# A change to a kernel

A Trainium2 kernel in Tile. Each change is traced through the code before it is run; then its result is given, and at the end why.

## The inputs

From the reference program:

~~~python
kernel_name = 'mk_pixart_seq_d2_seqx_r4_bf32a9'
~~~

The reference program's inputs, by name, type and shape:

~~~text
x: float32 [8, 512, 256]
cond_1024: float32 [8, 256]
ctx_768: float32 [8, 64, 192]
L0_xcond_adaln_w: float32 [2304, 256]
L0_xcond_adaln_b: float32 [2304]
L0_xcond_qn_w: float32 [16]
L0_xcond_qn_b: float32 [16]
L0_xcond_kn_w: float32 [16]
L0_xcond_kn_b: float32 [16]
L0_xcond_ca_in_w: float32 [768, 256]
L0_xcond_ca_in_b: float32 [768]
L0_xcond_ca_out_w: float32 [256, 256]
L0_xcond_ca_out_b: float32 [256]
L0_xcond_cond_w: float32 [256, 192]
L0_xcond_cond_b: float32 [256]
L0_xcond_w1: float32 [1024, 256]
L0_xcond_w3: float32 [1024, 256]
L0_xcond_w2: float32 [256, 1024]
L1_xcond_ln1_w: float32 [256]
L1_xcond_ln1_b: float32 [256]
L1_xcond_g1_w: float32 [256, 256]
L1_xcond_g1_b: float32 [256]
L1_xcond_b1_w: float32 [256, 256]
L1_xcond_b1_b: float32 [256]
L1_xcond_ln2_w: float32 [256]
L1_xcond_ln2_b: float32 [256]
L1_xcond_g2_w: float32 [256, 256]
L1_xcond_g2_b: float32 [256]
L1_xcond_b2_w: float32 [256, 256]
L1_xcond_b2_b: float32 [256]
L1_xcond_sa_wq: float32 [256, 1024]
L1_xcond_sa_wkv: float32 [256, 2048]
L1_xcond_sa_wo: float32 [1024, 256]
L1_xcond_sa_bo: float32 [256]
L1_xcond_ca_lnc_w: float32 [192]
L1_xcond_ca_lnc_b: float32 [192]
L1_xcond_ca_wq: float32 [256, 1024]
L1_xcond_ca_wkv: float32 [192, 2048]
L1_xcond_ca_wo: float32 [1024, 256]
L1_xcond_ca_bo: float32 [256]
L1_xcond_ff_w1: float32 [256, 1024]
L1_xcond_ff_b1: float32 [1024]
L1_xcond_ff_w2: float32 [1024, 256]
L1_xcond_ff_b2: float32 [256]
~~~

## The kernel

This version passes the check below. Parts that the changes do not touch are left out, as marked.

~~~python
from contextlib import ExitStack
import numpy as np
import concourse.bass as bass
import concourse.tile as tile
from concourse import mybir
from concourse.masks import make_identity
from concourse._compat import with_exitstack
F32 = mybir.dt.float32
I32 = mybir.dt.int32
AF = mybir.ActivationFunctionType
ALU = mybir.AluOpType
AX = mybir.AxisListType
ENG = mybir.EngineType
B, N, D, H, T, CD, FF = 8, 512, 256, 16, 64, 192, 1024
P = 128
NT = N // P
EPS0, EPS1 = 1e-6, 1e-5
HD0, HD1 = D // H, 64
DX = D + HD0
NPAIR = H // 2
# ... lines 21 to 29 left out
SH_SA, SC_SA, G_SA, SH_CA, SC_CA, G_CA, SH_FF, SC_FF, G_FF = (i * D for i in range(9))
# ... lines 31 to 34 left out
        self.before, self.after = [], []
def run_blocks(blocks, beside=None):
    beside = dict(beside or {})
    for fn in beside.pop(-1, []):
# ... lines 39 to 41 left out
        for lead, fn in bl.before:
            early.setdefault(max(i - lead, 0), []).append(fn)
        for lag, fn in bl.after:
# ... lines 45 to 47 left out
        for fn in early.get(i, []):
# ... lines 49 to 55 left out
        for fn in (*late.get(i, []), *beside.get(i, [])):
            fn()
        i += 1
def fast_path(ctx: ExitStack, tc: tile.TileContext, a: dict, out: bass.AP):
    nc = tc.nc
    const = ctx.enter_context(tc.tile_pool(name="const", bufs=1))
    xpool = ctx.enter_context(tc.tile_pool(name="xpool", bufs=1))
    small = ctx.enter_context(tc.tile_pool(name="small", bufs=4))
    dram = ctx.enter_context(tc.tile_pool(name="dram", bufs=2, space=bass.MemoryType.DRAM))
    psum = ctx.enter_context(tc.tile_pool(name="psum", bufs=2, space=bass.MemoryType.PSUM))
    turns, extra = [0], []
    def bank_s():
        return psum.tile([P, 2, 512], F32, tag="S", name="ps_S", bufs=2)
    def bank_o():
        return psum.tile([P, 512], F32, tag="O", name="ps_O", bufs=1)
    def bank_d():
        return psum.tile([P, 512], F32, tag="D", name="ps_D", bufs=1)
    def bank_x():
        turns[0] += 1
        n = turns[0] % (2 + len(extra))
        if n < len(extra):
            return extra[n]()
        return psum.tile([P, 512], F32, tag="X", name="ps_X", bufs=2)
    extra.append(bank_d)
    def mm(o, lhsT, rhs, start=True, stop=True):
        nc.tensor.matmul(o, lhsT, rhs, start=start, stop=stop)
    ident = const.tile([P, P], F32, name="ident")
# ... lines 83 to 91 left out
    chk = const.tile([P, 2, 128], F32, name="chk")
# ... lines 93 to 97 left out
    def col(name):
        lo, hi = _COLS[name]
        return cols[:, lo:hi]
    def row(name):
        lo, hi = _ROWS[name]
        return rows[:, lo:hi]
# ... lines 104 to 109 left out
    xs = [xpool.tile([P, NT, D], F32, name=f"x{b}") for b in range(B)]
# ... lines 111 to 122 left out
    ctxzT = const.tile([96, 2, B * T], F32, name="ctxzT")
# ... lines 124 to 127 left out
    def rstd_of(var, n, eps):
        r = small.tile([P, 64], F32, tag="rstd", name="rstd")
        nc.vector.tensor_scalar_add(r[:, :n], var, eps)
        nc.gpsimd.tensor_tensor(r[:, :n], r[:, :n], mhalf[:, :n], ALU.pow)
        return r
    def layernorm(dst, src, eps, parts=NT, width=D):
        st = small.tile([P, NT, 6], F32, tag="st", name="st")
        mv = small.tile([P, NT, 2], F32, tag="mv", name="mv")
        for t in range(parts):
            nc.vector.bn_stats(st[:, t, :], src[:, t, :])
            nc.vector.bn_aggr(mv[:, t, :], st[:, t, :])
        r = rstd_of(mv[:, :parts, 1], parts, eps)
# ... lines 140 to 145 stand in the diff
    w_q0 = keep0.tile([P, 2, D], F32, name="w_q0")
    w_o0 = keep0.tile([P, 2, D], F32, name="w_o0")
    kb0 = keep0.tile([P, 2, B, 2, T], F32, name="kb0")
    vb0 = keep0.tile([P, B, NPAIR, 2, HD0], F32, name="vb0")
    qk_cols = keep0.tile([P, 2], F32, name="qk_cols")
    modd = dram.tile([B, 9 * D], F32, name="modd")
    sa0 = l0.enter_context(ExitStack())
    wk = sa0.enter_context(tc.tile_pool(name="sa0", bufs=2, side="right"))
    hs = [wk.tile([P, NT, H, 32], F32, name=f"h{i}", bufs=1) for i in range(2)]
    sp_stack = ExitStack()
    sp = sp_stack.enter_context(tc.tile_pool(name="setup", bufs=1))
    cT = sp.tile([P, 2, B], F32, name="cT")
    adaw = sp.tile([P, 2, 9 * D], F32, name="adaw")
    scT = sp.tile([P, 2, B], F32, name="scT")
    sc32 = sp.tile([P, 2, 32], F32, name="sc32")
    c32 = sp.tile([P, 2, 32], F32, name="c32")
    sc0 = sp.tile([P, 2, P], F32, name="sc0")
    mod = sp.tile([P, 768], F32, name="mod")
    gb = sp.tile([P, D], F32, name="gb")
    ctxT = sp.tile([96, 2, B * T], F32, name="ctxT")
    condw = sp.tile([96, 2, D], F32, name="condw")
    wk0 = sp.tile([P, 2, D], F32, name="wk0")
# ... lines 168 to 173 stand in the diff
        load_k(ctxT, a["ctxT"], 96)
        load_k(condw, a["cond_wT"], 96)
        for j in range(4):
            nc.sync.dma_start(gb[32 * j : 32 * j + B, :], a["gb_b"][:, D * j : D * j + D].to_broadcast([B, D]))
        nc.sync.dma_start(ctx_in, a["ctx"].rearrange("(t p) d -> p t d", p=P))
# ... lines 179 to 183 left out
        load_k(w_q0, a["wqT"])
        load_k(w_o0, a["woT"])
# ... lines 186 to 194 stand in the diff
    nc.sync.dma_start(cT, a["cT"].rearrange("(k p) b -> p k b", p=P))
    for k in range(2):
        nc.scalar.dma_start(adaw[:, k, 0 : 2 * D], a["adaln_wT"][k * P : (k + 1) * P, 0 : 2 * D])
    for t in range(NT):
        nc.sync.dma_start(xs[0][:, t, :], a["x"][0][t * P : (t + 1) * P, :])
    nc.vector.memset(mod, 0.0)
    nc.vector.memset(gb, 0.0)
    nc.gpsimd.memset(hs[0][:, :, :, HD0 + 1 : 32], 0.0)
    nc.gpsimd.memset(hs[0][:, :, :, HD0 : HD0 + 1], 1.0)
    nc.gpsimd.memset(sc32, 0.0)
    nc.gpsimd.memset(c32, 0.0)
# ... lines 206 to 211 left out
    nc.scalar.activation(scT, cT, AF.Tanh, scale=0.5)
# ... lines 213 to 222 left out
        ps = bank_x()
# ... lines 224 to 230 left out
    def modulation_end():
        ps = bank_x()
# ... lines 233 to 238 left out
    def modulation_columns():
        ps = bank_x()
        for c in range(4):
            nc.tensor.transpose(ps[:, c * P : (c + 1) * P], mod[:, c * P : (c + 1) * P], ident)
# ... lines 243 to 247 left out
    kvT = sp.tile([P, 2, B * T], F32, name="kvT")
    def context0(m):
        ps = bank_x()
        for kc in range(2):
            mm(ps, condw[:, kc, m * P : (m + 1) * P], ctxT[:, kc, :], kc == 0, kc == 1)
        nc.vector.tensor_scalar_add(kvT[:, m, :], ps, col("condb")[:, m : m + 1])
    def keys0(m):
# ... lines 255 to 263 stand in the diff
            mm(ps[:, :D], kvT[:, kc, t * P : (t + 1) * P], wv0[:, kc, :], kc == 0, kc == 1)
        pv = ps[:, :D].rearrange("p (h e d) -> p h e d", e=2, d=HD0)
        bv = row("bv").rearrange("p (h e d) -> p h e d", e=2, d=HD0)
        for i in range(2):
            r = slice(T * i, T * i + T)
# ... lines 269 to 275 stand in the diff
            for j in range(4):
                mm(ps[32 * j : 32 * j + 32, :D], c32[:, k, :], gbw[:, k, D * j : D * j + D], k == 0, k == 1)
        nc.vector.tensor_tensor(gb, ps[:, :D], gb, ALU.add)
    def modulation1_columns():
        ps = bank_x()
        for k in range(2):
            nc.tensor.transpose(ps[:, k * P : (k + 1) * P], gb[:, k * P : (k + 1) * P], ident)
        nc.vector.tensor_copy(gbT.rearrange("p (j k) b -> p k j b", j=4),
                              ps[:, :D].rearrange("p (k j r) -> p k j r", k=2, j=4)[:, :, :, 0:B])
    def modulation1_end():
        for (am, bm, lo, w, wb) in ((a1, b1, 0, "ln1w", "ln1b"), (a2, b2, 4, "ln2w", "ln2b")):
            for k in range(2):
                nc.vector.tensor_scalar(am[:, k, :], gbT[:, lo + k, :], 1.0, col(w)[:, k : k + 1],
                                        ALU.add, ALU.mult)
                nc.vector.tensor_scalar(bm[:, k, :], gbT[:, lo + k, :], 1.0, col(wb)[:, k : k + 1],
# ... lines 291 to 303 stand in the diff
        hT = pool.tile([P, 2, N], F32, tag="hT", name="hT", bufs=bufs)
        for k in range(2):
            ps = bank_x()
            for t in range(NT):
# ... lines 308 to 313 stand in the diff
        return z
    def add_row(b, r):
        nc.gpsimd.tensor_tensor(xs[b], xs[b], r[:, None, :].to_broadcast([P, NT, D]), ALU.add)
    def project_tile(ps, j, lhsT, w, nk, t):
        for k in range(nk):
            mm(ps[:, j * D : (j + 1) * D], lhsT(k)[:, t * P : (t + 1) * P], w[:, k, :], k == 0, k == nk - 1)
    def project_out(qp, lhsT, w, nk, take):
        ps = bank_x()
        for j in range(2):
            project_tile(ps, j, lhsT, w, nk, 2 * qp + j)
        take(qp, ps.rearrange("p (j d) -> p j d", j=2))
    def add_to(b):
        def take(qp, ps):
            x = xs[b][:, 2 * qp : 2 * qp + 2, :]
            nc.vector.tensor_tensor(x, ps, x, ALU.add)
        return take
    def add_gated(pool, b, gate):
        def take(qp, ps):
            tmp = pool.tile([P, 2, D], F32, tag="tmp", name="tmp", bufs=1)
            nc.vector.tensor_tensor(tmp, ps, gate[:, None, :].to_broadcast([P, 2, D]), ALU.mult)
            x = xs[b][:, 2 * qp : 2 * qp + 2, :]
            nc.vector.tensor_tensor(x, x, tmp, ALU.add)
        return take
# ... lines 337 to 341 left out
    def at(i, fn):
        beside.setdefault(max(i, -1), []).append(fn)
    CYCLE = H + 2
    X0, X1 = 9, 13
    def batch1(b):
        s = {}
        base = CYCLE * b
# ... lines 349 to 362 stand in the diff
                                        shift[:, None].to_broadcast([P, NT, H, HD0]), ALU.add)
        def first_modulated(c, par=None):
            lv = parts(s["ln"], c, par)
            n = lv.shape[2]
            hv = s["hv"][:, :, 8 * c : 8 * c + 8] if par is None else s["hv"][:, :, 8 * c + par : 8 * c + 8 : 2]
# ... lines 368 to 370 left out
            nc.vector.tensor_tensor(hv, lv, sh, ALU.add)
# ... lines 372 to 374 left out
        def head_centre(c, par=None):
            hv = s["hv"][:, :, 8 * c : 8 * c + 8] if par is None else s["hv"][:, :, 8 * c + par : 8 * c + 8 : 2]
            sh = [P, NT, hv.shape[2]]
            mean = small.tile(sh, F32, tag=f"mean{sh[2]}", name="mean", bufs=2)
            nc.vector.tensor_reduce(mean, hv, AX.X, ALU.add)
# ... lines 380 to 429 left out
        def group_back(g):
# ... lines 431 to 444 left out
            if g == 3:
                at_, x = s["attn"], xs[b]
                gate = s["bc"][:, None, 2 * D : 3 * D].to_broadcast([P, NT, D])
                nc.gpsimd.tensor_tensor(at_, at_, gate, ALU.mult)
                nc.gpsimd.tensor_tensor(x, x, at_, ALU.add)
        n = 0
        for g in range(4):
            for kt in range(NT):
                while n in (X0, X1):
                    n += 1
                i = base + n
                blocks[i] = block(g, kt)
                if g == 0 and kt == 0:
# ... lines 458 to 464 stand in the diff
                            head_var(0, 0)
                            head_scale(0, 0, nc.vector)
# ... lines 467 to 472 stand in the diff
                        at(1, lambda: head_scale(0, 1))
                        at(2, lambda: first_modulated(1))
# ... lines 475 to 483 stand in the diff
                            at(i - 5, lambda c=c: head_var(c))
# ... lines 485 to 490 left out
                n += 1
# ... lines 492 to 501 stand in the diff
        def turn():
            s["hT"] = transposed(wk2, s["z"], b, modT[:, 2:4, :], modT[:, 0:2, :])
        def queries(c):
            ps = bank_x()
            for k in range(2):
                mm(ps, w_q0[:, k, c * P : (c + 1) * P], s["hT"][:, k, :], k == 0, k == 1)
            s[c] = q = wk2.tile([P, N], F32, tag="q0", name="q0", bufs=2)
            nc.vector.tensor_scalar_add(q, ps, col("bq")[:, c : c + 1])
        def block(c):
            def score():
                pss = [bank_s() for _ in range(2)]
                for j in range(4):
                    r = slice(32 * j, 32 * j + 32)
                    mm(pss[j // 2][:, j % 2, :], kb0[r, c, b, :, :].rearrange("p e t -> p (e t)"), s[c][r, :])
                for u in range(2):
                    s["p", c, u] = p = wk.tile([P, 2, N], F32, tag="p", name="p", bufs=4)
                    nc.scalar.activation(p, pss[u], AF.Exp, scale=HD0 ** -0.5)
            def value():
# ... lines 520 to 528 left out
                den = wk2.tile([P, N], F32, tag="den", name="den", bufs=1)
# ... lines 530 to 533 left out
                s["rec", c] = rec = wk2.tile([P, 8 * N // P], F32, tag="rec", name="rec", bufs=2)
                nc.sync.dma_start(rec, flat(dd))
            return Block([score], [value])
        def inverse(c):
            rec = s["rec", c]
            nc.vector.reciprocal(rec, rec)
            s["rb", c] = rb = wk2.tile([P, N], F32, tag="rb", name="rb", bufs=1)
            rd = dram.tile([4, 2, N], F32, tag="rec0", name="rec0")
            nc.sync.dma_start(flat(rd), rec)
            check(rec)
# ... lines 544 to 553 stand in the diff
            at(base + n + 5, lambda c=c: scaled(c))
        for qp in range(2):
            at(base + CYCLE + 1 + qp, lambda qp=qp: project_out(qp, lambda k: s["oT", k], w_o0, 2,
# ... lines 557 to 567 stand in the diff
            if f == 0:
                s["hid"] = wk3.tile([P, 8, N], F32, tag="hid", name="hid", bufs=1)
            fs = slice(f * P, (f + 1) * P)
            pss = []
            for w in (w_1, w_3):
# ... lines 573 to 575 left out
                pss.append(ps)
            t = wk3.tile([P, N], F32, tag="t", name="t")
            nc.scalar.activation(t, pss[0], AF.Tanh, scale=0.5)
            nc.vector.scalar_tensor_tensor(t, t, 1.0, pss[0], ALU.add, ALU.mult)
            nc.vector.tensor_tensor(s["hid"][:, f, :], pss[1], t, ALU.mult)
        def down(t):
            qp, j = divmod(t, 2)
            if j == 0:
                s["ps"] = bank_x()
# ... lines 585 to 592 stand in the diff
            at(base + 16 + t, lambda t=t: down(t))
# ... lines 594 to 620 stand in the diff
        t1 = wk.tile([P, N], F32, tag="t1", name="t1")
        t2 = wk.tile([P, N], F32, tag="t2", name="t2")
# ... lines 623 to 627 left out
        nc.gpsimd.tensor_tensor(dst, t1, t2, ALU.add)
    kv1_stack = ExitStack()
    kv1 = {}
    def open_keys1():
        kv1["pool"] = pool = kv1_stack.enter_context(tc.tile_pool(name="kv1", bufs=2))
        kv1["w"] = w = pool.tile([96, 2, H * HD1], F32, name="w_ck", bufs=1)
        load_k(w, a["ca_wk2"], 96)
        for n in ("rope_c", "rope_s2"):
            kv1[n] = t = pool.tile([P, T], F32, name=f"t_{n}", bufs=1)
            nc.sync.dma_start(t, a[n][:, 0:T])
    def keys1(p):
# ... lines 639 to 645 stand in the diff
        nc.sync.dma_start(k_d[:, p], kv1[p].rearrange("p (b t) -> p b t", b=B))
    wk2 = wk3 = w_1 = w_3 = w_2 = None
    wpool = nk = rope_c = rope_s = w_sq = w_sk = w_sv = w_so = ready = None
    def open_cross():
        nonlocal wk2
        sp_stack.close()
        wk2 = l0.enter_context(tc.tile_pool(name="ca0", bufs=2))
        open_keys1()
    def open_ff():
        nonlocal wk3, w_1, w_3, w_2
        kv1_stack.close()
        wk3 = l0.enter_context(tc.tile_pool(name="ff0", bufs=2))
        w_1, w_3, w_2 = (wk3.tile([P, k, n // k], F32, tag=name, name=name, bufs=1)
# ... lines 659 to 661 left out
    def open_block1():
        nonlocal wpool, nk, rope_c, rope_s, w_sq, w_sk, w_sv, w_so
        sa0.close()
        wpool = ctx.enter_context(tc.tile_pool(name="wpool", bufs=5, side="right"))
        nk = ctx.enter_context(tc.tile_pool(name="nk", bufs=1, side="right"))
# ... lines 667 to 671 left out
    def first_norm():
        nonlocal ready
        ready = normed(nk, 0, EPS1)
        add_row(0, row("sabo"))
    def first_turn():
        nonlocal ready
# ... lines 678 to 692 stand in the diff
    extra.clear()
    cross = {}
    kvs = []
    def kv_first():
        w = wpool.tile([P, 2, NPAIR, 2, T], F32, tag="w4", name="kv", bufs=1)
        kvs.append((w[:, 0], w[:, 1]))
# ... lines 699 to 708 left out
        cross.update(v=load_w("ca_wvp", 1, 96), o=load_w("ca_wo", 2), q=load_w("ca_wq2", 0),
                     s=load_table("rope_s2", "s"))
    def cross_values(wk, p):
        ps = bank_x()
# ... lines 713 to 717 left out
    with tc.tile_pool(name="ph4", bufs=2) as wk:
        NG = H // 4
        kb, vb = kv_first()
        first_rows = []
# ... lines 722 to 724 left out
        def batch4(b):
            s = {}
            base = 2 * NG * b
            def rows_():
                s["z"] = normed(nk, b, EPS1)
                add_row(b, row("sabo"))
            def turn():
# ... lines 732 to 753 left out
            def queries(g, pss=None):
                turned(g, w_sq, "q", pss)
# ... lines 756 to 850 left out
        for b, (score, value, sums, inverse, scaled, out_tiles, _) in enumerate(todo):
            base = 2 * NG * b
# ... lines 853 to 862 left out
        def slots():
            n = B * NG * NT
            for i in range(-2, n + 1):
# ... lines 866 to 871 left out
                if i % 2:
                    for fn in steps.get(i // 2, []):
                        fn()
# ... lines 875 to 878 left out
            first_rows.append(normed(nk, 0, EPS1))
            add_row(0, row("cabo"))
            for p in range(NPAIR):
                cross_values(wk, p)
                if p % 2:
                    (sums_back, inverse, inverse_back, lambda g: None)[p // 2](NG - 1)
# ... lines 885 to 890 stand in the diff
            slots()
    w_co, w_cq, rope_s2, ready = cross["o"], cross["q"], cross["s"], first_rows[1]
    extra.extend([bank_d, bank_o])
    with tc.tile_pool(name="ph5", bufs=2) as wk:
# ... lines 895 to 906 stand in the diff
                turned_rows[i] = transposed((nk, wk)[i % 2], turned_rows[i], i % B, am, bm, 1)
        ss = [{} for _ in range(B)]
        def outer(b, pp):
            s = ss[b]
            if pp == 0:
                s["vw"] = wk.tile([P, NPAIR, D], F32, tag="vw", name="vw")
            ps = bank_x()
            for i in range(2):
                p = 2 * pp + i
                mm(ps[:, i * D : (i + 1) * D], kvs[b % 2][1][:, p, :, :].rearrange("p e k -> p (e k)"), w_co[:, p, :])
            nc.scalar.copy(s["vw"][:, 2 * pp : 2 * pp + 2, :], ps.rearrange("p (i d) -> p i d", i=2))
        def queries(n):
            b, p = divmod(n, NPAIR)
            if b == B:
                return
            ps = bank_x()
            for k in range(2):
                mm(ps, w_cq[:, k, p * P : (p + 1) * P], turned_rows[b][:, k, :], k == 0, k == 1)
            ss[b][p] = q = wk.tile([P, N], F32, tag="q", name="q", bufs=7)
            rope_pair(wk, ps[:, None, :], rope_c[:, None, :], rope_s2[:, None, :], [P, 1, N], q[:, None, :])
        def score(b, pp):
# ... lines 928 to 932 left out
            s["p", pp] = pr = wk.tile([P, 2, N], F32, tag="p", name="p", bufs=8)
# ... lines 934 to 964 left out
        def out_tile(b, t, lhsT, w):
            s = ss[b]
# ... lines 967 to 973 stand in the diff
        def up(b, ff):
# ... lines 975 to 977 left out
            ps = bank_s()
            for i in range(2):
                f = 2 * ff + i
                for k in range(2):
                    mm(ps[:, i, :], w_f1[:, k, f * P : (f + 1) * P], turned_rows[B + b][:, k, :], k == 0, k == 1)
            for i in range(2):
                f = 2 * ff + i
# ... lines 985 to 997 stand in the diff
            two = small.tile([1, 2], F32, name="two")
            for i, op in enumerate((ALU.max, ALU.min)):
                nc.vector.tensor_reduce(two[:, i : i + 1], ps[0:1, i * P : (i + 1) * P], AX.X, op)
            low = small.tile([1, 1], F32, name="low")
            nc.vector.tensor_scalar(low, two[:, 1:2], 1.0 / BOUND, 1.0, ALU.is_gt, ALU.mult)
            good = const.tile([1, 1], I32, name="good")
            nc.vector.tensor_scalar(good, two[:, 0:1], BOUND, low, ALU.is_lt, ALU.mult)
            return good
        def cross():
# ... lines 1007 to 1026 stand in the diff
                        if j == 1:
                            inverse(b - 1, 1)
# ... lines 1029 to 1033 left out
                        load_kb(b + 1)
                        load_vb(b + 1)
# ... lines 1036 to 1049 stand in the diff
                    if b == 0 and ff < 3:
                        (lambda: scaled(B - 1, 0), lambda: inverse(B - 1, 1), lambda: scaled(B - 1, 1))[ff]()
# ... lines 1052 to 1054 left out
                turn(B + b + 1)
                for t in range(4):
                    down(b, t)
# ... lines 1058 to 1064 stand in the diff
            return feed_forward()
# ... lines 1066 to 1068 left out
        self.before, self.after = [], []
def pipeline(items):
    early, late = {}, {}
    for i, it in enumerate(items):
        for lead, fn in it.before:
            early.setdefault(max(i - lead, 0), []).append(fn)
        for lag, fn in it.after:
            late.setdefault(i + 2 + lag, []).append(fn)
    n = len(items)
    i = 0
    while i < n + 2 or any(k >= i for k in late):
        for fn in early.get(i, []):
# ... lines 1081 to 1088 left out
        for fn in late.get(i, []):
            fn()
        i += 1
def general_path(ctx: ExitStack, tc: tile.TileContext, a: dict, out: bass.AP):
    nc = tc.nc
    const = ctx.enter_context(tc.tile_pool(name="const", bufs=1))
    xpool = ctx.enter_context(tc.tile_pool(name="xpool", bufs=1))
    wpool = ctx.enter_context(tc.tile_pool(name="wpool", bufs=7))
    small = ctx.enter_context(tc.tile_pool(name="small", bufs=4))
    psum = ctx.enter_context(tc.tile_pool(name="psum", bufs=2, space=bass.MemoryType.PSUM))
    def bank(tag, bufs):
        return psum.tile([P, 512], F32, tag=tag, name=f"ps_{tag}", bufs=bufs)
    def bank_s():
        return bank("S", 3)
    def bank_t():
        return bank("T", 1)
    def bank_o():
        return bank("O", 2)
    def bank_x():
        return bank("X", 2)
    def mm(o, lhsT, rhs, start=True, stop=True):
        nc.tensor.matmul(o, lhsT, rhs, start=start, stop=stop)
    ident = const.tile([P, P], F32, name="ident")
# ... lines 1112 to 1122 left out
    def col(name):
        lo, hi = _COLS[name]
        return cols[:, lo:hi]
    def row(name):
        lo, hi = _ROWS[name]
        return rows[:, lo:hi]
    xs = [xpool.tile([P, NT, D], F32, name=f"x{b}") for b in range(B)]
# ... lines 1130 to 1137 left out
    ctxzT = const.tile([96, 2, B * T], F32, name="ctxzT")
# ... lines 1139 to 1142 left out
    def rstd_of(var, n, eps):
        r = small.tile([P, 64], F32, tag="rstd", name="rstd")
        nc.vector.tensor_scalar_add(r[:, :n], var, eps)
        nc.gpsimd.tensor_tensor(r[:, :n], r[:, :n], mhalf[:, :n], ALU.pow)
        return r
    def layernorm(dst, src, eps, parts=NT, width=D):
        st = small.tile([P, NT, 6], F32, tag="st", name="st")
        mv = small.tile([P, NT, 2], F32, tag="mv", name="mv")
        for t in range(parts):
            nc.vector.bn_stats(st[:, t, :], src[:, t, :])
            nc.vector.bn_aggr(mv[:, t, :], st[:, t, :])
        r = rstd_of(mv[:, :parts, 1], parts, eps)
        for t in range(parts):
            nc.vector.tensor_scalar(dst[:, t, :width], src[:, t, :], mv[:, t, 0:1], r[:, t : t + 1],
                                    ALU.subtract, ALU.mult)
    l0 = ctx.enter_context(ExitStack())
    keep0 = l0.enter_context(tc.tile_pool(name="keep0", bufs=1))
# ... lines 1160 to 1165 left out
    with tc.tile_pool(name="setup", bufs=1) as sp:
        cT = sp.tile([P, 2, B], F32, name="cT")
# ... lines 1168 to 1174 left out
        ctx_in = sp.tile([P, 4, CD], F32, name="ctx_in")
# ... lines 1176 to 1221 left out
            nc.vector.tensor_scalar_add(kT0[:, m, :], ps, col("bk")[:, m : m + 1])
        gb = sp.tile([B, 4 * D], F32, name="gb")
        linear_rows(gb, cT, gbw, gbb, 4 * D)
        gbT = sp.tile([P, 8, B], F32, name="gbT")
# ... lines 1226 to 1233 left out
        ctx_z = sp.tile([P, 4, CD], F32, name="ctx_z")
# ... lines 1235 to 1239 left out
            nc.vector.tensor_scalar(ctxzT[:, k, :], ps[:96, :], col("lncw")[:96, k : k + 1],
                                    col("lncb")[:96, k : k + 1], ALU.mult, ALU.add)
# ... lines 1242 to 1247 left out
    def spread(dst, b, lo, n):
        ps = bank_x()
        mm(ps[:, :n], selb[:, b, :], mod[:, lo : lo + n])
        nc.scalar.copy(dst, ps[:, :n])
    def softmax_rows(ps, p, den):
        nm = small.tile([P, 1], F32, tag="nm", name="nm")
        nc.vector.tensor_reduce(nm, ps, AX.X, ALU.max, negate=True)
        nc.scalar.activation(p, ps, AF.Exp, bias=nm, accum_out=den)
    def softmax_groups(ps, p):
        pv, sv = (t.rearrange("p (g k) -> p g k", g=8) for t in (p, ps))
# ... lines 1258 to 1266 left out
        ps = bank_t()
# ... lines 1268 to 1291 left out
    with tc.tile_pool(name="ph1", bufs=2) as wk:
# ... lines 1293 to 1295 left out
            def norm():
                bc = wk.tile([P, 3 * D], F32, tag="bc", name="bc")
                spread(bc[:, 0 : 2 * D], b, SH_SA, 2 * D)
                spread(bc[:, 2 * D : 3 * D], b, G_SA, D)
                h = wk.tile([P, NT, DX], F32, tag="h", name="h")
                nc.gpsimd.memset(h[:, :, D:DX], 0.0)
                layernorm(h, xs[b], EPS0)
                hx = h[:, :, 0:D]
                nc.gpsimd.tensor_tensor(hx, hx, bc[:, None, D : 2 * D].to_broadcast([P, NT, D]), ALU.mult)
                nc.gpsimd.tensor_tensor(hx, hx, bc[:, None, 0:D].to_broadcast([P, NT, D]), ALU.add)
                z = wk.tile([P, NT, DX], F32, tag="zx", name="zx")
                nc.gpsimd.memset(z[:, :, D:DX], 0.0)
                hv = hx.rearrange("p t (h d) -> p t h d", d=HD0)
                zv = z[:, :, 0:D].rearrange("p t (h d) -> p t h d", d=HD0)
                mean = small.tile([P, NT, H], F32, tag="mean", name="mean", bufs=2)
                nc.vector.tensor_reduce(mean, hv, AX.X, ALU.add)
                nc.vector.tensor_scalar_mul(mean, mean, 1.0 / HD0)
                nc.vector.tensor_tensor(zv, hv, mean[:, :, :, None].to_broadcast([P, NT, H, HD0]), ALU.subtract)
                sq = wk.tile([P, NT, D], F32, tag="tok", name="sq")
                nc.scalar.activation(sq, z[:, :, 0:D], AF.Square)
                var = small.tile([P, NT, H], F32, tag="var", name="var", bufs=2)
                nc.vector.tensor_reduce(var, sq.rearrange("p t (h d) -> p t h d", d=HD0), AX.X, ALU.add)
                nc.vector.tensor_scalar_mul(var, var, 1.0 / HD0)
                r = rstd_of(var.rearrange("p t h -> p (t h)"), NT * H, EPS0)
                rv = r.rearrange("p (t h) -> p t h", t=NT)
                nc.vector.tensor_tensor(zv, zv, rv[:, :, :, None].to_broadcast([P, NT, H, HD0]), ALU.mult)
                s.update(bc=bc, h=h, z=z)
# ... lines 1323 to 1401 left out
    with tc.tile_pool(name="ph2", bufs=2) as wk:
# ... lines 1403 to 1405 left out
            def prepare():
                gate = wk.tile([P, D], F32, tag="gate", name="gate", bufs=3)
                spread(gate, b, G_CA, D)
                hT = normed_T(wk, xs[b], b, EPS0, modT[:, 2:4, :], modT[:, 0:2, :])
                tsl = slice(b * T, (b + 1) * T)
                for c in range(2):
                    ps = bank_x()
                    for k in range(2):
                        mm(ps, w_q0[:, k, c * P : (c + 1) * P], hT[:, k, :], k == 0, k == 1)
                    q = wk.tile([P, N], F32, tag="q", name="q", bufs=4)
                    nc.vector.tensor_scalar(q, ps, col("bq")[:, c : c + 1], HD0 ** -0.5, ALU.add, ALU.mult)
                    kb = wk.tile([P, 8, T], F32, tag="kb", name="kb", bufs=4)
                    nc.gpsimd.tensor_tensor(kb, kT0[:, None, c, tsl].to_broadcast([P, 8, T]),
                                            col("mask")[:, :, None].to_broadcast([P, 8, T]), ALU.mult)
                    s[c] = (q, kb)
                ps = bank_x()
                for half in range(2):
                    o = ps[half * T : (half + 1) * T, 0:D]
                    for k in range(2):
                        mm(o, kvT[:, k, tsl], wv0[:, k, :], k == 0, False)
                    mm(o, ones[:, :T], row("bv"), False, True)
                vb = wk.tile([P, 8, 2, HD0], F32, tag="vb", name="vb", bufs=3)
                nc.gpsimd.memset(vb, 0.0)
                pv = ps[:, 0:D].rearrange("p (h e d) -> p h e d", e=2, d=HD0)
                for half in range(2):
                    r = slice(half * T, (half + 1) * T)
                    nc.scalar.copy(vb[r, :, half, :], pv[r, :, half, :])
                s.update(gate=gate, vb=vb)
# ... lines 1434 to 1463 left out
                nc.vector.tensor_tensor(tmp, ps, s["gate"][:, None, :].to_broadcast([P, 2, D]), ALU.mult)
# ... lines 1465 to 1477 left out
    with tc.tile_pool(name="ph3", bufs=2) as wk:
        def prepare3(b):
            gate = wk.tile([P, D], F32, tag="gate", name="gate")
            spread(gate, b, G_FF, D)
            return gate, normed_T(wk, xs[b], b, EPS0, modT[:, 6:8, :], modT[:, 4:6, :])
        ready = prepare3(0)
# ... lines 1484 to 1520 left out
        ps = bank_x()
# ... lines 1522 to 1528 left out
        def take(qp, ps):
            x = xs[b][:, 2 * qp : 2 * qp + 2, :]
            nc.vector.tensor_tensor(x, ps, x, ALU.add)
        return take
    with tc.tile_pool(name="ph4", bufs=2) as wk:
# ... lines 1534 to 1536 left out
            def norm():
                s["hT"] = normed_T(wk, xs[b], b, EPS1, a1, b1)
# ... lines 1539 to 1600 left out
    w_f2 = load_w("ff_w2")
    with tc.tile_pool(name="ph5", bufs=2) as wk:
# ... lines 1603 to 1605 left out
            def norm():
                s["hT"] = normed_T(wk, xs[b], b, EPS1, a1, b1)
# ... lines 1608 to 1656 left out
            def queries(p):
                s[p] = rope_tokens(wk, w_cq, s["hT"], p, "q")
# ... lines 1659 to 1668 left out
    with tc.tile_pool(name="ph6", bufs=2) as wk:
        ready = normed_T(wk, xs[0], 0, EPS1, a2, b2)
# ... lines 1671 to 1686 left out
        good = fast_path(fast, tc, a, out)
# ... lines 1688 to 1761 left out
~~~

## The check

Each version is built for the chip and then run in the instruction-level simulator with its race detector on. The run must end, and the outputs must be finite and agree with the reference within bounds. A version can fail by a data race, a semaphore race, a deadlock, NaN or inf, wrong values, a read of memory that it has not written, or a refusal by the build. The simulator fills memory that was never written with NaN and refuses most reads of bytes that still belong to an earlier tile. Tile gives a tile its slot at its first write; tiles of one tag take their slots in the order in which the code first writes them, while other ready work may be reordered; a deadlock over slots is found when the kernel is built.

## Change 1, to the kernel above

~~~diff
--- before.py
+++ after.py
@@ -140,6 +140,24 @@
         for t in range(parts):
             nc.vector.tensor_scalar(dst[:, t, :width], src[:, t, :], mv[:, t, 0:1], r[:, t : t + 1],
                                     ALU.subtract, ALU.mult)
+    def norm_pieces(dst, x, eps, width=D):
+        s = {}
+        def stats(t0):
+            if t0 == 0:
+                s["st"] = small.tile([P, NT, 6], F32, tag="st", name="st")
+                s["mv"] = small.tile([P, NT, 2], F32, tag="mv", name="mv")
+            for t in range(t0, t0 + 2):
+                nc.vector.bn_stats(s["st"][:, t, :], x[:, t, :])
+            for t in range(t0, t0 + 2):
+                nc.vector.bn_aggr(s["mv"][:, t, :], s["st"][:, t, :])
+            if t0:
+                s["r"] = rstd_of(s["mv"][:, :, 1], NT, eps)
+        def apply():
+            d = dst()
+            for t in range(NT):
+                nc.vector.tensor_scalar(d[:, t, :width], x[:, t, :], s["mv"][:, t, 0:1], s["r"][:, t : t + 1],
+                                        ALU.subtract, ALU.mult)
+        return [lambda: stats(0), lambda: stats(2), apply]
     l0 = ctx.enter_context(ExitStack())
     keep0 = l0.enter_context(tc.tile_pool(name="keep0", bufs=1))
     modT = keep0.tile([P, 8, B], F32, name="modT")
@@ -168,6 +186,7 @@
     wv0 = sp.tile([P, 2, D], F32, name="wv0")
     gbw = sp.tile([P, 2, 4 * D], F32, name="gbw")
     ctx_in = sp.tile([P, 4, CD], F32, name="ctx_in")
+    bk_even = sp.tile([P, 2], F32, name="bk_even")
     def load_k(dst, src, p=P):
         nc.sync.dma_start(dst, src.rearrange("(k p) f -> p k f", p=p))
     def load_rest():
@@ -186,9 +205,9 @@
         for b in range(2, B):
             load_x(b)
     def awake(n):
-        ps = bank_s()
+        ps = bank_o()
         for _ in range(n):
-            mm(ps[:, 0, 0:256], ident, chk.rearrange("p i c -> p (i c)"))
+            mm(ps[:, 0:256], ident, chk.rearrange("p i c -> p (i c)"))
     first_mod = bank_x()
     ms = ExitStack()
     ms.enter_context(tc.manual_schedule(engines={ENG.PE, ENG.DVE, ENG.Activation, ENG.Pool}))
@@ -255,9 +274,10 @@
         ps = bank_x()
         for kc in range(2):
             mm(ps, wk0[:, kc, m * P : (m + 1) * P], kvT[:, kc, :], kc == 0, kc == 1)
-        for e in range(2):
-            nc.vector.tensor_scalar(kb0[:, m, :, e, :], ps.rearrange("p (b t) -> p b t", b=B),
-                                    col("bk")[:, m : m + 1], col("parity")[:, e : e + 1], ALU.add, ALU.mult)
+        pv = ps.rearrange("p (b t) -> p b t", b=B)
+        nc.scalar.activation(kb0[:, m, :, 0, :], pv, AF.Identity, bias=bk_even[:, m : m + 1], scale=col("parity")[:, 0:1])
+        nc.vector.tensor_scalar(kb0[:, m, :, 1, :], pv, col("bk")[:, m : m + 1], col("parity")[:, 1:2],
+                                ALU.add, ALU.mult)
     def values0(t):
         ps = bank_x()
         for kc in range(2):
@@ -269,7 +289,7 @@
             for e in range(2):
                 nc.vector.tensor_tensor(vb0[T * e : T * e + T, 2 * t + i, :, e, :], pv[r, :, e, :], bv[r, :, e, :],
                                         ALU.add)
-    gbT = sp.tile([P, 8, B], F32, name="gbT")
+    gbT = keep0.tile([P, 8, B], F32, name="gbT")
     def modulation1():
         ps = bank_x()
         for k in range(2):
@@ -291,13 +311,12 @@
                                         ALU.add, ALU.mult)
                 nc.vector.tensor_tensor(bm[:, k, :], bm[:, k, :], gbT[:, lo + 2 + k, :], ALU.add)
     ctx_z = sp.tile([P, 4, CD], F32, name="ctx_z")
-    def context1():
-        for k in range(2):
-            ps = bank_x()
-            for t in range(4):
-                nc.tensor.transpose(ps[:96, t * P : (t + 1) * P], ctx_z[:, t, k * 96 : (k + 1) * 96], ident)
-            nc.vector.tensor_scalar(ctxzT[:, k, :], ps[:96, :], col("lncw")[:96, k : k + 1],
-                                    col("lncb")[:96, k : k + 1], ALU.mult, ALU.add)
+    def context1(k):
+        ps = bank_x()
+        for t in range(4):
+            nc.tensor.transpose(ps[:96, t * P : (t + 1) * P], ctx_z[:, t, k * 96 : (k + 1) * 96], ident)
+        nc.vector.tensor_scalar(ctxzT[:, k, :], ps[:96, :], col("lncw")[:96, k : k + 1],
+                                col("lncb")[:96, k : k + 1], ALU.mult, ALU.add)
     def spread(dst, b, lo, n):
         nc.sync.dma_start(dst, modd[b : b + 1, lo : lo + n].to_broadcast([P, n]))
     def transposed(pool, z, b, am, bm, bufs=2):
@@ -308,6 +327,12 @@
                 nc.tensor.transpose(ps[:, t * P : (t + 1) * P], z[:, t, k * P : (k + 1) * P], ident)
             nc.scalar.activation(hT[:, k, :], ps, AF.Identity, bias=bm[:, k, b : b + 1], scale=am[:, k, b : b + 1])
         return hT
+    def normed_in_pieces(pool, b, eps, take):
+        def rows_():
+            z = pool.tile([P, NT, D], F32, tag="z", name="z", bufs=1)
+            take(z)
+            return z
+        return norm_pieces(rows_, xs[b], eps)
     def normed(pool, b, eps):
         z = pool.tile([P, NT, D], F32, tag="z", name="z", bufs=1)
         layernorm(z, xs[b], eps)
@@ -349,14 +374,18 @@
         def parts(v, c, par):
             hd = slice(8 * c, 8 * c + 8) if par is None else slice(8 * c + par, 8 * c + 8, 2)
             return v.rearrange("p t (h d) -> p t h d", d=HD0)[:, :, hd]
-        def norm():
-            s["bc"] = bc = wk.tile([P, 3 * D], F32, tag="bc", name="bc")
-            s["h"] = hs[b % 2]
-            s["hv"] = s["h"][:, :, :, 0:HD0]
-            s["ln"] = ln = wk.tile([P, NT, D], F32, tag="ln", name="ln", bufs=1)
-            layernorm(ln, xs[b], EPS0)
-            if b:
-                spread(bc, b, SH_SA, 3 * D)
+        def norm(n):
+            if n == 0:
+                s["bc"] = bc = wk.tile([P, 3 * D], F32, tag="bc", name="bc")
+                s["h"] = hs[b % 2]
+                s["hv"] = s["h"][:, :, :, 0:HD0]
+                s["ln"] = wk.tile([P, NT, D], F32, tag="ln", name="ln", bufs=1)
+                s["pieces"] = norm_pieces(lambda: s["ln"], xs[b], EPS0)
+                if b:
+                    spread(bc, b, SH_SA, 3 * D)
+            s["pieces"][n]()
+            if b and n == 2:
+                ln, bc = s["ln"], s["bc"]
                 nc.gpsimd.tensor_tensor(ln, ln, bc[:, None, D : 2 * D].to_broadcast([P, NT, D]), ALU.mult)
                 shift = bc[:, 0:D].rearrange("p (h d) -> p h d", d=HD0)
                 nc.gpsimd.tensor_tensor(s["hv"], ln.rearrange("p t (h d) -> p t h d", d=HD0),
@@ -458,7 +487,8 @@
                     if b == 0:
                         def before():
                             head_rows()
-                            norm()
+                            for n in range(3):
+                                norm(n)
                             nc.vector.tensor_copy(qk_cols, cols[:, 0:2])
                             first_modulated(0, 0)
                             head_centre(0, 0)
@@ -467,6 +497,7 @@
                         def gate():
                             spread(s["bc"][:, 2 * D : 3 * D], b, G_SA, D)
                         at(-1, before)
+                        at(0, lambda: awake(3))
                         at(0, lambda: first_modulated(0, 1))
                         at(0, lambda: head_centre(0, 1))
                         at(1, lambda: head_var(0, 1))
@@ -475,9 +506,10 @@
                         at(3, lambda: head_centre(1))
                         at(4, lambda: head_var(1))
                         at(4, lambda: head_scale(1))
-                        at(6, gate)
+                        at(5, gate)
                     else:
-                        at(i - 10, norm)
+                        for n in range(3):
+                            at(i - 11 + n, lambda n=n: norm(n))
                         at(i - 6, head_rows)
                         for c in range(2):
                             at(i - 6, lambda c=c: head_centre(c))
@@ -492,10 +524,15 @@
     def batch2(b):
         s = {}
         base = CYCLE * (b + 1)
-        def prepare():
-            s["gate"] = gate = wk2.tile([P, D], F32, tag="gate", name="gate", bufs=3)
-            spread(gate, b, G_CA, D)
-            s["z"] = normed(wk2, b, EPS0)
+        def prepare(n):
+            if n == 0:
+                s["gate"] = gate = wk2.tile([P, D], F32, tag="gate", name="gate", bufs=3)
+                spread(gate, b, G_CA, D)
+                s["pieces"] = normed_in_pieces(wk2, b, EPS0, lambda z: s.update(z=z))
+            s["pieces"][n]()
+            if n < 2:
+                return
+            gate = s["gate"]
             gb = wk2.tile([P, D], F32, tag="gb", name="gb", bufs=1)
             nc.gpsimd.tensor_tensor(gb, gate, row("cab0"), ALU.mult)
             add_row(b, gb)
@@ -544,10 +581,11 @@
             nc.sync.dma_start(rb, rd.rearrange("j e n -> (j e) n")[:, None, :].to_broadcast([8, HD0, N]))
         def scaled(c):
             nc.vector.tensor_tensor(s["oT", c], s["oT", c], s["rb", c], ALU.mult)
-        at(base + 3, prepare)
-        at(base + 5, turn)
-        at(base + 6, lambda: queries(0))
-        at(base + 7, lambda: queries(1))
+        for n in range(3):
+            at(base + 3 + n, lambda n=n: prepare(n))
+        at(base + 6, turn)
+        at(base + 7, lambda: queries(0))
+        at(base + 8, lambda: queries(1))
         for c, n in enumerate((X0, X1)):
             blocks[base + n] = block(c)
             at(base + n + 3, lambda c=c: inverse(c))
@@ -557,11 +595,13 @@
                                                             add_gated(wk2, b, s["gate"])))
     def batch3(b):
         s = {}
-        base = CYCLE * (b + 2) + (3 if b in (B - 3, B - 2) else 0)
-        def prepare():
-            s["gate"] = gate = wk3.tile([P, D], F32, tag="gate3", name="gate3")
-            spread(gate, b, G_FF, D)
-            s["z"] = normed(wk2, b, EPS0)
+        base = CYCLE * (b + 2) + (3 if b in (B - 3, B - 2) else -2 if b == B - 1 else 0)
+        def prepare(n):
+            if n == 0:
+                s["gate"] = gate = wk3.tile([P, D], F32, tag="gate3", name="gate3")
+                spread(gate, b, G_FF, D)
+                s["pieces"] = normed_in_pieces(wk2, b, EPS0, lambda z: s.update(z=z))
+            s["pieces"][n]()
         def turn():
             s["hT"] = transposed(wk2, s["z"], b, modT[:, 6:8, :], modT[:, 4:6, :])
         def up(f):
@@ -585,8 +625,9 @@
             project_tile(s["ps"], j, lambda k: s["hid"][:, k, :], w_2, 8, t)
             if j == 1:
                 add_gated(wk2, b, s["gate"])(qp, s["ps"].rearrange("p (j d) -> p j d", j=2))
-        at(base + 5, prepare)
-        at(base + 7, turn)
+        for n, i in enumerate((5, 5, 5) if b == B - 1 else (4, 5, 7)):
+            at(base + i, lambda n=n: prepare(n))
+        later.append((base + 7, turn))
         for f in range(8):
             at(base + 8 + f, lambda f=f: up(f))
         for t in range(4):
@@ -594,27 +635,31 @@
     blocks = [Block([], []) for _ in range(CYCLE * (B + 2))]
     for b in range(B):
         batch1(b)
+    ctx_pieces = norm_pieces(lambda: ctx_z, ctx_in, EPS1, CD)
     at(-1, load_rest)
+    at(-1, lambda: awake(3))
     at(0, lambda: nc.vector.tensor_copy(sc32[:, :, 0:B], scT))
     at(1, modulation)
     at(3, modulation_columns)
-    at(3, modulation_end)
+    at(4, modulation_end)
     at(4, lambda: context0(0))
     at(5, lambda: context0(1))
-    at(6, lambda: nc.gpsimd.memset(vb0, 0.0))
+    at(5, lambda: nc.vector.tensor_scalar(bk_even, col("bk"), col("parity")[:, 0:1], 1.0, ALU.mult, ALU.mult))
+    at(6, lambda: nc.gpsimd.memset(hs[1][:, :, :, HD0 + 1 : 32], 0.0))
+    at(6, lambda: nc.gpsimd.memset(hs[1][:, :, :, HD0 : HD0 + 1], 1.0))
     at(7, lambda: keys0(0))
-    at(8, lambda: keys0(1))
-    for h in hs[1:]:
-        at(5, lambda h=h: nc.gpsimd.memset(h[:, :, :, HD0 + 1 : 32], 0.0))
-        at(5, lambda h=h: nc.gpsimd.memset(h[:, :, :, HD0 : HD0 + 1], 1.0))
-    for t, i in enumerate((9, 9, 11, 12)):
+    at(8, lambda: nc.gpsimd.memset(vb0, 0.0))
+    at(9, lambda: keys0(1))
+    for t, i in enumerate((10, 11, 14, 15)):
         at(i, lambda t=t: values0(t))
-    at(9, lambda: layernorm(ctx_z, ctx_in, EPS1, 4, CD))
-    at(12, lambda: nc.vector.tensor_copy(c32[:, :, 0:B], cT))
-    at(13, modulation1)
-    at(13, context1)
-    at(14, modulation1_columns)
-    at(15, modulation1_end)
+    for n, i in enumerate((10, 11, 13)):
+        at(i, ctx_pieces[n])
+    at(13, lambda: nc.vector.tensor_copy(c32[:, :, 0:B], cT))
+    at(15, modulation1)
+    at(16, modulation1_columns)
+    at(16, lambda: context1(0))
+    at(17, lambda: context1(1))
+    at(3 * CYCLE, modulation1_end)
     k_d = dram.tile([P, NPAIR, B, T], F32, name="k_d", bufs=1)
     v_d = dram.tile([P, NPAIR, B, T], F32, name="v_d", bufs=1)
     def rope_pair(wk, ps, c, sn, shape, dst):
@@ -639,7 +684,7 @@
         ps = bank_x()
         for k in range(2):
             mm(ps, kv1["w"][:, k, p * P : (p + 1) * P], ctxzT[:, k, :], k == 0, k == 1)
-        kv1[p] = q = kv1["pool"].tile([P, N], F32, tag="q", name="q", bufs=3)
+        kv1[p] = q = kv1["pool"].tile([P, N], F32, tag="q", name="q", bufs=5)
         rope_pair(kv1["pool"], ps.rearrange("p (j n) -> p j n", j=B), kv1["rope_c"][:, None, :], kv1["rope_s2"][:, None, :],
                   [P, B, T], q.rearrange("p (j n) -> p j n", j=B))
     def store_keys1(p):
@@ -678,15 +723,18 @@
         ready = transposed(nk, ready, 0, a1, b1, 1)
     at(CYCLE, open_cross)
     for p in range(NPAIR):
-        at(CYCLE + 2 + 2 * p, lambda p=p: keys1(p))
-        at(CYCLE + 5 + 2 * p, lambda p=p: store_keys1(p))
-    at(2 * CYCLE + 2, open_ff)
+        at(CYCLE + 4 + p, lambda p=p: keys1(p))
+        at(CYCLE + 8 + p, lambda p=p: store_keys1(p))
+    at(2 * CYCLE, open_ff)
     at(CYCLE * B + X1 + 3, open_block1)
-    at(CYCLE * (B + 1) + 10, first_norm)
-    at(CYCLE * (B + 1) + 12, first_turn)
+    at(CYCLE * (B + 1) + 1, first_norm)
+    at(CYCLE * (B + 1) + 3, first_turn)
+    later = []
     for b in range(B):
         batch2(b)
         batch3(b)
+    for i, fn in later:
+        at(i, fn)
     run_blocks(blocks, beside)
     ms.close()
     l0.close()
@@ -885,6 +933,8 @@
             scaled(NG - 1, [nc.gpsimd, nc.vector])
             load_vb(0)
             first_rows.append(transposed(nk, first_rows[0], 0, a1, b1, 1))
+            first_rows.append(normed(nk, 1, EPS1))
+            add_row(1, row("cabo"))
             for qp in range(2):
                 out_tiles(qp)
         with tc.manual_schedule(engines={ENG.PE, ENG.DVE, ENG.Activation, ENG.Pool}):
@@ -895,12 +945,17 @@
         w_f1 = load_w("ff_w1", 1)
         w_f2 = load_w("ff_w2", 3)
         kvs.append(tuple(wk.tile([P, NPAIR, 2, T], F32, name=n, bufs=1) for n in ("kb", "vb")))
-        turned_rows = {0: ready}
-        def rows_(i):
+        turned_rows = {0: ready, 1: first_rows[2]}
+        pieces = {}
+        def rows_(i, n=None):
             if i < 2 * B:
                 b = i % B
-                turned_rows[i] = normed(nk, b, EPS1)
-                add_row(b, row("ffb2" if i // B else "cabo"))
+                if not n:
+                    pieces[i] = normed_in_pieces(nk, b, EPS1, lambda z: turned_rows.update({i: z}))
+                for piece in pieces[i] if n is None else pieces[i][n : n + 1]:
+                    piece()
+                if n in (None, 2):
+                    add_row(b, row("ffb2" if i // B else "cabo"))
         def turn(i):
             if i < 2 * B:
                 am, bm = ((a1, b1), (a2, b2))[i // B]
@@ -967,7 +1022,10 @@
             if t % 2 == 0:
                 s["ps"] = bank_x()
             project_tile(s["ps"], t % 2, lhsT, w, 8, t)
-            if t % 2:
+            if b == B - 1 and w is w_f2 and t > 1:
+                x = xs[b][:, t, :]
+                nc.vector.tensor_tensor(x, s["ps"][:, (t % 2) * D : (t % 2 + 1) * D], x, ALU.add)
+            elif t % 2:
                 add_to(b)(t // 2, s["ps"].rearrange("p (j d) -> p j d", j=2))
         def cross_out(b, t):
             out_tile(b, t, lambda k: ss[b]["p", k // 2][:, k % 2, :], ss[b]["vw"])
@@ -985,13 +1043,17 @@
                 nc.scalar.activation(s["hid"][:, f, :], ps[:, i, :], AF.Gelu, bias=col("ffb1")[:, f : f + 1])
         def down(b, t):
             out_tile(b, t, lambda k: ss[b]["hid"][:, k, :], w_f2)
-            if t % 2:
+            if b == B - 1 and t > 1:
+                nc.sync.dma_start(out[b][P * t : P * t + P], xs[b][:, t, :])
+            elif t % 2:
                 lo = P * (t - 1)
                 nc.sync.dma_start(out[b][lo : lo + 2 * P].rearrange("(t p) d -> p t d", p=P), xs[b][:, t - 1 : t + 1, :])
-        def within():
+        def extremes():
             top = small.tile([P, 2], F32, name="top")
             for i, op in enumerate((ALU.max, ALU.min)):
                 nc.vector.tensor_reduce(top[:, i : i + 1], chk[:, i, :], AX.X, op)
+            return top
+        def within(top):
             ps = bank_x()
             for i in range(2):
                 nc.tensor.transpose(ps[0:1, i * P : (i + 1) * P], top[:, i : i + 1], ident)
@@ -1007,20 +1069,22 @@
             LEAD = 3
             for n in range(LEAD):
                 queries(n)
+                if n:
+                    outer(0, n - 1)
             for z in kvs[1]:
                 nc.gpsimd.memset(z, 0.0)
             for b in range(B):
                 for j in range(NPAIR):
                     if j % 2 == 0:
+                        queries(NPAIR * b + j + LEAD)
                         score(b, j // 2)
                     if b and j in (5, 6):
                         cross_out(b - 1, j - 4)
-                    queries(NPAIR * b + j + LEAD)
-                    if (b, j) == (0, 1):
-                        rows_(1)
+                    if j % 2:
+                        queries(NPAIR * b + j + LEAD)
                     if j < 2:
-                        outer(b, 2 * j)
-                        outer(b, 2 * j + 1)
+                        for pp in (2 * j, 2 * j + 1) if b else (2 + j,):
+                            outer(b, pp)
                     if b:
                         if j == 0:
                             scaled(b - 1, 0)
@@ -1036,14 +1100,14 @@
                     if j == 4:
                         sums(b, 0)
                         turn(b + 1)
-                    if j == 5:
-                        rows_(b + 2)
+                    if j > 4:
+                        rows_(b + 2, j - 5)
                     if j == 6:
                         inverse(b, 0)
                     if j == 7:
                         sums(b, 1)
         def feed_forward():
-            good = None
+            good = top = None
             for b in range(B):
                 for ff in range(4):
                     up(b, ff)
@@ -1058,7 +1122,9 @@
                     if t == 1:
                         rows_(B + b + 2)
                 if b == 1:
-                    good = within()
+                    top = extremes()
+                if b == 2:
+                    good = within(top)
             return good
         with tc.manual_schedule(engines={ENG.PE, ENG.DVE, ENG.Activation, ENG.Pool}):
             cross()
~~~

### Trace

1. Hunks in order.
- `norm_pieces`: a layernorm split into three calls; `small` tags `st`, `mv`, `rstd` (4 slots each).
- `bk_even` [P,2] added to `setup`.
- `awake` moves from `bank_s` to `bank_o` (tag `O`, one slot).
- `keys0`: even half on ScalarE, odd half on VectorE, same PSUM bank.
- `gbT` moves from `sp` to `keep0`.
- `context1(k)`: one bank per call. `normed_in_pieces`: tag `z`, one slot.
- `batch1.norm(n)`, `batch2.prepare(n)`, `batch3.prepare(n)` are split, with new slot numbers; the loop over `n` also stands in batch1's else branch.
- Prologue slots renumbered; kv1 `q` 3 to 5 slots; `open_ff`, `first_norm`, `first_turn` earlier.
- ph4/ph5: `normed(nk, 1)` earlier, `rows_` in pieces, queries/outer reordered, last output split by tile, `within` split.

2. `norm_pieces`: `stats(0)` makes st and mv and fills t=0,1; `stats(2)` fills t=2,3 and makes r; `apply` reads mv and r. For ctx these are at slots 10, 11, 13. Can r be recycled first? Between 11 and 13 the printed lines show no other rstd user (the body of `head_var(c)`, of b=1 at 18-5=13, is left out), so one tile against four slots. That closes for the visible users. `d[:, t, :width]` with width 192 matches `ctx_z`.

3. `keys0`: scale*ps + bias = parity0*ps + bk*parity0 = (ps+bk)*parity0, the old value. `bk_even` is written at slot 5 and read at slots 7 and 9. Both readers touch one bank; the Trainium skill's PSUM page says two engines on one bank and quadrant collide, and Tile's same-bank tracking orders the pair within the tensor. Closed.

4. `gbT`: `modulation1_columns` writes it at 16, `modulation1_end` reads it at 54. `open_cross` closes `sp` at 18, but `gbT` is now in `keep0`. `ctx_z`, `gb`, `c32` are last used at 17, 16, 15. Closed.

5. kv1: `keys1(p)` at 22+p, `store_keys1(p)` at 26+p, last at 33; `open_ff` at 36. At most five `q` tiles are live with store(0) ordered before keys1(4). Two more tiles cost 4096 B; kv1 is then 8192+256+256+10240+8192 = 27136 B, below ff0, whose three weights and `hid` alone take 24576+16384. Closed.

6. `z`, one slot in wk2: batch2 writes at base+5 and turns at base+6; batch3 of the previous batch writes at 7 and turns at 7, its turn registered last through `later`. For b=5,6 both are at 10; for b=7 write at 3 and turn at 5 of cycle 9. Closed.

7. batch1's scheduling loop. The counter is set by `n = 0`, then each trip does `while n in (X0, X1): n += 1`, `i = base + n`, `blocks[i] = block(g, kt)` and finally `n += 1`. The diff puts into the else branch, in batch1's own scope:
`for n in range(3):`
`at(i - 11 + n, lambda n=n: norm(n))`
Does this loop reuse the counter? `norm(n)` and the lambda have their own n, but the `for` target is batch1's n. The loop inside `before()` is local to `before`, so b=0 is untouched.

8. By hand for b=0: n = 0..8, 10..12, 14..17, sixteen blocks, last at 17. For b=1, base 18: first trip n=0, i=18; the else branch leaves n=2; `n += 1` gives 3. The following blocks get n = 3,4,5,6,7,8,10,11,12,14,15,16,17,18,19. Hence (3,0) is at 34, (3,1) at 35, (3,2) at 36 and (3,3) at 37. Hidden lines before `n += 1` would have to reset n to avoid this; nothing printed does.

9. For b=2, base 36: `blocks[36] = block(0, 0)` overwrites batch 1's (3,2). Slots 37 and 38 are not written by batch 2, so 37 keeps batch 1's (3,3). Blocks in order are therefore batch 1 (3,0), (3,1), batch 2 (0,0), batch 1 (3,3). The same occurs at every boundary from b=1/2 to b=6/7. Batch 7 spills into empty cycle 8.

10. What does that do to PSUM? The value lines of batch1 are left out. The layout (`hs` of 32 columns per head, four heads per group, `bank_o` with `bufs=1`, `group_back(g)`) points to one `O` tile per group, summed over kt 0..3 and read after kt=3. Under it, batch 2's (0,0) value makes a new `O` tile and is issued on PE ahead of batch 1's (3,3) value, which still writes the old one. The old tile is released only after (3,3) and the read that follows it. PE order is fixed by `tc.manual_schedule(engines={ENG.PE, ...})`. So the PE instruction for (0,0) waits for a release that needs a later PE instruction: a cycle that the build finds.

11. If `O` were held otherwise, what remains? Batch 1's third key tile of group 3 is lost, so four heads attend to three quarters of their keys, for batches 1 to 6. Group 3 also ends two slots later, at 37 plus a lag, while batch2's `prepare(0)` reads `xs[1]` at 36+3 = 39; the residual update may come after the statistics. Both give finite wrong values.

12. `awake` on `O`: calls at -1 and 0, before any group's values have been summed at the printed slots; the tile has no reader, and start=True makes each product stand alone. Not a further fault on the printed lines.

13. ph5: `turned_rows = {0: ready, 1: first_rows[2]}`. first_rows holds normed 0, transposed 0, normed 1, so index 2 is batch 1's rows. nk's single `z` is rewritten after `transposed` has read the first one. `turn(1)` at j=4 of b=0 reads it, then `rows_(2, 0..2)` at j=5..7 rewrites it. Closed.

14. Queries in `cross`: even j issues before the score and odd j after the cross_out; each index still occurs once. `outer(0, 0)` and `outer(0, 1)` run in the lead, and 2, 3 at j=0,1. `q` has 7 slots. Closed. The last output: t=2,3 of b=7 are added and stored singly, t=1 stores the pair 0,1. `within(top)` at b=2 reads `top` from b=1 through its own tile. Closed.

15. Weighing. The clobbered counter is certain from printed lines: a lost block and an interleaving of two batches' groups. With the one-slot `O` tile the interleaving stops at the build as a slot cycle, ahead of any values. The wrong values of step 11 stand second, should the hidden value code hold `O` differently. Forecast: a deadlock.

Verdict before the run: it deadlocks (chance of passing: 4 in 100).

### Result

The version deadlocked.

~~~text
DeadlockException: Deadlock detected!
Tile gate_2705 (needed by I-2706, InstDMACopy from kernel.py::321) is waiting for a slot of tag 'gate' (without tag= or offset=, a tile's tag is its name) of pool 'ca0' (bufs=3); all of that tag's slots are held by gate_1407, gate_2062, gate_820.
Tile bc_1539 (needed by I-1541, InstDMACopy from kernel.py::321) is waiting for a slot of tag 'bc' (without tag= or offset=, a tile's tag is its name) of pool 'sa0' (bufs=2); all of that tag's slots are held by bc_475, bc_967.
Tile gate3_2736 (needed by I-2737, InstDMACopy from kernel.py::321) is waiting for a slot of tag 'gate3' (without tag= or offset=, a tile's tag is its name) of pool 'ff0' (bufs=2); all of that tag's slots are held by gate3_1438, gate3_2093.
Tile ps_O_1356 (needed by I-1357, InstMatmult from kernel.py::81) is waiting for a slot of tag 'O' of pool 'psum' (bufs=1); all of that tag's slots are held by ps_O_1304.
If the tiles on a line above must be live at the same time, raise bufs= for their tag or give some of them another tag.
  line 1824, in kernel: with tile.TileContext(nc) as tc:
~~~

## Trying a fix

Steps 7 to 10 found it: the `for n in range(3)` in batch1's else branch overwrites the block counter. `ps_O_1356`, batch 2's group 0, likely waits for `ps_O_1304`, batch 1's unfinished group 3; `gate_2705`, `bc_1539` and `gate3_2736` wait behind it. A separate loop name restores the counter.

~~~diff
--- before.py
+++ after.py
@@ -509,6 +509,6 @@
                         at(5, gate)
                     else:
-                        for n in range(3):
-                            at(i - 11 + n, lambda n=n: norm(n))
+                        for piece in range(3):
+                            at(i - 11 + piece, lambda piece=piece: norm(piece))
                         at(i - 6, head_rows)
                         for c in range(2):
~~~

With its own name the loop leaves `n` at 0, so each batch fills offsets 0 to 8, 10 to 12 and 14 to 17, and no batch overwrites another's block. The single `O` tile is then finished group by group. The other new loops in batch2 and batch3 do not overwrite a live counter. The risk is a fault hidden so far, in the wider `kv1` pool, the single `z` slot or the reordered last phases; the counts closed in the trace, so a pass is likely. Chance of passing: 89 in 100.

The patched version passed the check.

The pass confirms that the renamed target cures the fault; the patched version was not run on a chip. The patch adds no order and gives up no overlap or part of the change, and no second place needs mending. That `O` is "finished group by group", and that the other three tiles wait behind it, rest on left-out value lines. No run tested any other hunk alone.

## Why change 1 failed

A `for` statement assigns its target in the enclosing function, and Python gives the loop no scope of its own. The default in `lambda n=n: norm(n)` protects the value that the call receives, not batch1's `n`, which the next `i = base + n` reads. Before the change the else branch placed `norm` by one call, `at(i - 10, norm)`, with no loop over `n` on the printed lines, so the counter moved only at its own lines.

On a chip. The build stops while the instructions are being ordered, so no program exists and nothing reaches a chip.

The trace in hindsight. The forecast of a deadlock was right. Steps 7 to 10 decided it and hold: the counter runs 0, 3, 4 and on to 19, and slot 36 is written twice. Step 9's "empty cycle 8" is loose, since batch2 places batch 7's blocks there at 153 and 157, but the slots of the spill, 144 and 145, are free. Step 10 inferred one `O` tile per group from left-out value lines, and the message supports that. Step 2 rested in part on the left-out body of `head_var`, and step 12 on the printed `awake` calls only. The wrong values of step 11, the lost (3,2) and the possibly late residual, were not reached by a run; they have the same cause and go with it. The patched version keeps the moves closed in steps 3 to 6 and 12 to 14, and it passed with all of them together.

To carry over. When a change adds a loop inside a function that places work by a hand-advanced counter, check that the loop target is not that counter, or any other variable of the function whose earlier value is still read after the loop, and run the counter by hand past the new loop for a batch that takes that branch.
